# A change to a kernel

A Trainium2 kernel in raw Bass. Each change is traced through the code before it is run; then its result is given, and at the end why.

## The inputs

The reference program's inputs, by name, type and shape:

~~~text
x: float32 [16, 512, 256]
adj: float32 [16, 512, 512]
L0_gnn_W1: float32 [256, 256]
L0_gnn_a_src1: float32 [8, 32]
L0_gnn_a_dst1: float32 [8, 32]
L0_gnn_g1: float32 [256]
L0_gnn_b1: float32 [256]
L0_gnn_W2: float32 [256, 256]
L0_gnn_a_src2: float32 [1, 256]
L0_gnn_a_dst2: float32 [1, 256]
L0_gnn_g2: float32 [256]
L0_gnn_b2: float32 [256]
L1_gnn_W_q: float32 [256, 256]
L1_gnn_b_q: float32 [256]
L1_gnn_W_k: float32 [256, 256]
L1_gnn_b_k: float32 [256]
L1_gnn_W_v: float32 [256, 256]
L1_gnn_b_v: float32 [256]
L1_gnn_w_g: float32 [512]
L1_gnn_b_g: float32 []
~~~

## The kernel

This version passes the check below. Parts that the changes do not touch are left out, as marked.

~~~python
from contextlib import ExitStack
import concourse.bass as bass
from concourse import mybir
F32 = mybir.dt.float32
F32R = mybir.dt.float32r
ALU = mybir.AluOpType
ACT = mybir.ActivationFunctionType
AX_X = mybir.AxisListType.X
P = 128
START = 3
class Batch:
    def __init__(self, register, shift=0):
        self.register, self.shift = register, shift
    def count(self, per_batch, more=0):
        return self.register * per_batch + (self.shift * per_batch + more + START)
class Banks:
    def __init__(self, fills, size, filled, emptied):
        self.fills, self.size, self.filled, self.emptied = fills, size, filled, emptied
# ... lines 19 to 28 left out
    def wait_filled(self, eng, b, key):
        eng.wait_ge(self.filled, self.fill_count(b, key))
    def wait_emptied(self, eng, b, key):
        eng.wait_ge(self.emptied[self.by[key]], self.empty_count(b, key))
    def wait_free(self, pe, b, key):
# ... lines 34 to 36 left out
        else:
            last = max(m for m in range(len(self.fills)) if m % self.size == self.bank(key))
            later = [engine for _, engine in self.fills[last:]]
            pe.wait_ge(self.emptied[later[0]], b.count(self.total[later[0]], 1 - later.count(later[0])))
# ... lines 41 to 43 left out
):
    B, N, D = x.shape
    H, DH = a_src1.shape
    IT = N // P
    KT = D // P
    QUADS = H // 4
    HALF = DH // QUADS
    SCALE = float(DH) ** -0.5
# ... lines 52 to 62 left out
    with ExitStack() as ctx:
# ... lines 64 to 97 left out
        fc_cols = sb("fc_cols", [P, 2, IT, 64])
# ... lines 99 to 101 left out
        v2 = sb("v2", [P, IT, D + 2])
# ... lines 103 to 110 left out
        adj_t = sb("adj_t", [P, IT, N])
# ... lines 112 to 114 left out
        qk_f32 = sb("qk_f32", [P, KT, N])
        out_rows = qk_f32[:].rearrange("p k (c d) -> p (k c) d", d=D)
        normed_1 = out_rows
        q_hi = sb("q_hi", [P, KT, N], F32R)
        q_lo = sb("q_lo", [P, KT, N], F32R)
        k_hi = sb("k_hi", [P, KT, N], F32R)
        k_lo = sb("k_lo", [P, KT, N], F32R)
        ac_f32 = sb("ac_f32", [64, N])
        ac_parts = sb("ac_parts", [P, N], F32R)
        ac_hi, ac_lo = ac_parts[0:64, :], ac_parts[64:P, :]
# ... lines 125 to 177 left out
        parts_split = counted("parts_split")
# ... lines 179 to 187 left out
        front_fills = [(("feat", 0, m), "act") for m in range(KT)] + [(("st", 0), "act")] \
            + [(("exp_t", jt), "act") for jt in range(IT)] + [(("cols", 0), "act")] \
            + [(("g", h), "act") for h in range(4)] + [(("h", 0, n), "vec") for n in range(2)] \
            + [(("g", h), "act") for h in range(4, H)]
# ... lines 192 to 199 stand in the diff
        def max_fills(heads):
            return [(("max", h, it), "vec") for h in heads for it in range(IT)]
        def score_fills(steps):
            return [(("score", n, g), "act") for n in steps for g in range(4)]
# ... lines 204 to 206 left out
        Bb = Banks(
            [(("feat", m), "act") for m in range(KT)] + [(("q", m), "act") for m in range(KT)]
            + [(("k", m), "act") for m in range(KT)] + [(("ac",), "act")] + [(("v", n), "vec") for n in range(2)]
            + MAX_AND_SCORES
            + [(("den",), "vec")] + [(("back", n), "vec") for n in range(2)],
            2, counted("b_filled"), {"act": counted("b_emptied_act"), "vec": counted("b_emptied_vec")})
        def bank_a(ring, key):
            return ring_a[:, ring.bank(key), :]
        def bank_b(key):
            return ring_b[:, Bb.bank(key), :]
        def as_rows(bank):
            return bank.rearrange("p (t d) -> p t d", d=D)
# ... lines 219 to 248 left out
        def _(sp):
            for s in loop_sems:
                sp.sem_inc(s, START)
            for dst, src in weight_loads:
                sp.dma_start(dst, src, allow_slow_non_contiguous=True).then_inc(weights_loaded, 16)
            sp.dma_start(adj_rows[:], adj_tiles[0]).then_inc(adj_loaded, 16)
            sp.dma_start(x_rows[:], x_tiles[0]).then_inc(x_loaded, 16)
            sp.wait_ge(consts_made, CONSTS)
            for dst, src in late_loads:
                sp.dma_start(dst, src, allow_slow_non_contiguous=True).then_inc(weights_loaded, 16)
            q_raw, k_raw = q_stack[:].bitcast(F32), k_stack[:].bitcast(F32)
            sp.dma_start(k_raw[96:98, :, :], ones_row.unsqueeze(1).broadcast_to((2, H, N))).then_inc(stack_consts, 16)
            sp.dma_start(q_raw[98:100, :, :], ones_row.unsqueeze(1).broadcast_to((2, H, N))).then_inc(stack_consts, 16)
            for n in range(N // P):
                sp.dma_start(k_raw[104:104 + H, :, n * P:(n + 1) * P], minus_head_f32).then_inc(stack_consts, 16)
            def load_x(b, n):
                sp.wait_ge(x2_ready, b.count(IT // 2, IT // 2))
                sp.dma_start(x_rows[:], x_tiles[n]).then_inc(x_loaded, 16)
            def load_adj(n):
                sp.dma_start(adj_rows[:], adj_tiles[n]).then_inc(adj_loaded, 16)
            def load_adj_again(b, after, n):
                sp.wait_ge(exp_adj_ready, after.count(IT, IT))
                sp.dma_start(adj_rows[:], adj_tiles[n]).then_inc(adj_loaded_again, 16)
            def stacks(b):
                for name, rows, parts in (("q", q_raw, (q_hi, q_hi)), ("k", k_raw, (k_hi, None, k_hi))):
                    Bb.wait_emptied(sp, b, (name, KT - 1))
# ... lines 275 to 281 stand in the diff
                                                     (k_raw, ac_hi, 32), (k_raw, ac_lo, 32))):
                    sp.dma_start(rows[96 + n:97 + n, :, :],
                                 part[r:r + 1, :].bitcast(F32).unsqueeze(1).broadcast_to((1, H, N))
                                 ).then_inc(stacks_loaded, 16)
            def move(rows, n, part):
                for g in range(4):
                    sp.dma_start(rows[32 * n:32 * n + 32, g:H:4, :],
                                 part[32 * g:32 * g + 32, :, :].bitcast(F32)).then_inc(stacks_loaded, 16)
            def maxima(b, q):
                Bb.wait_emptied(sp, b, ("max_t", q))
                sp.dma_start(q_raw[104 + 4 * q:108 + 4 * q, 4 * q:4 * q + 4, :],
                             max_t[:, q, :].bitcast(F32).unsqueeze(1).broadcast_to((4, 4, N))
                             ).then_inc(max_loaded, 16)
            def store(b, n):
                sp.wait_ge(out_ready, b.count(IT // 2, IT // 2))
                sp.dma_start(out_tiles[n], out_rows).then_inc(stored, 16)
            sp.wait_ge(exp_adj_ready, Batch(0).count(IT, IT))
# ... lines 299 to 301 left out
            def round_of(n, a, b, into, again, source):
                A.wait_filled(sp, b, ("adj_t", IT - 1))
# ... lines 304 to 317 left out
            sp.wait_ge(stored, 16 * B + START)
        @block.gpsimd
        def _(pool):
# ... lines 321 to 327 left out
            pool.affine_select(out=select_f32, in_=select_f32, compare_op=ALU.not_equal, fill=1.0, base=-64,
                               pattern=[[-1, H], [0, P]], channel_multiplier=1).then_inc(consts_made, 1)
            pool.affine_select(out=minus_head_f32, in_=minus_head_f32, compare_op=ALU.not_equal, fill=-1.0,
                               base=0, pattern=[[-1, H], [0, P]], channel_multiplier=1).then_inc(consts_made, 1)
# ... lines 332 to 334 left out
            pool.affine_select(out=select_f32, in_=select_f32, compare_op=ALU.not_equal, fill=1.0, base=-96,
                               pattern=[[-1, H], [0, P]], channel_multiplier=1).then_inc(consts_made, 1)
            for n, rows in enumerate((q_stack, k_stack)):
                pool.wait_ge(consts_made, 16 + n)
                pool.memset(rows[96:P, :, :].bitcast(F32), 0.0).then_inc(consts_made, 1)
            pool.wait_ge(consts_made, CONSTS)
            def inverse_deviation(b, layer):
# ... lines 342 to 347 stand in the diff
                jt = STEPS[n][1]
                pool.tensor_tensor(p, p, adj_t[:, jt:jt + 1, :].broadcast_to((P, 4, N)),
                                   ALU.mult).then_inc(probs_b_pool, 1)
            def first(a, n):
                inverse_deviation(a, 0)
# ... lines 353 to 363 stand in the diff
        @block.scalar
        def _(act):
            act.wait_ge(weights_loaded, 16 * N_WEIGHT_LOADS)
            act.mul(qk_bias[:, 2, :], qk_bias[:, 0, :], SCALE).then_inc(scaled_bias, 1)
            act.wait_ge(scaled_bias, 1)
            b_done = Bb.emptied["act"]
            def a_features(ring, r, layer):
                for m in range(KT):
                    key = ("feat", layer, m)
                    ring.wait_filled(act, r, key)
                    nc.scalar.activation((feat_b, feat_a)[layer][:, m, :], bank_a(ring, key), ACT.Identity,
                                         bias=gb[:, 2 * layer + 1, m:m + 1],
                                         scale=gb[:, 2 * layer, m:m + 1]).then_inc(ring.emptied["act"], 1)
            def exp_adjacency(b, before):
                act.wait_ge(adj_max_ready, b.count(IT, IT))
                if before is not None:
                    act.wait_ge(probs_a_used, before.count(A_PROBS, NS))
                for it in range(IT):
                    nc.scalar.activation(exp_adj[:, it, :], adj_rows[:, it, :], ACT.Exp,
                                         bias=neg_adj_max[:, it:it + 1]).then_inc(exp_adj_ready, 1)
            def exp_adjacency_turned(ring, r, b):
                act.wait_ge(probs_a_ready, b.count(A_PROBS))
                for jt in range(IT):
                    ring.wait_filled(act, r, ("exp_t", jt))
                    nc.scalar.activation(exp_adj_t[:, jt, :], bank_a(ring, ("exp_t", jt)),
                                         ACT.Copy).then_inc(ring.emptied["act"], 1)
            def factor_rows(ring, r, b, layer):
                heads = H if layer == 0 else 1
                act.wait_ge(t_max_ready, b.count(2, layer + 1))
                bank = bank_a(ring, ("st", layer))
                nc.scalar.activation(fc_rows[64:64 + heads, :], bank[0:heads, :], ACT.Exp,
                                     bias=t_max[0:heads, 2:3], scale=1.0 - SLOPE)
                nc.scalar.activation(g_hl[64:64 + heads, :], bank[0:heads, :], ACT.Exp,
                                     bias=t_max[0:heads, 2:3], scale=1.0 - SLOPE).then_inc(exp_rows_ready, 1)
                nc.scalar.activation(fc_rows[0:heads, :], bank[32:32 + heads, :], ACT.Exp,
                                     bias=t_max[32:32 + heads, 1:2])
                nc.scalar.activation(fc_rows[32:32 + heads, :], bank[32:32 + heads, :], ACT.Exp,
                                     bias=t_max[32:32 + heads, 2:3], scale=-(1.0 - SLOPE)).then_inc(ring.emptied["act"], 1)
            def factor_columns(ring, r, layer):
                ring.wait_filled(act, r, ("cols", layer))
                nc.scalar.activation(fc_cols[:, layer, :, :],
                                     bank_a(ring, ("cols", layer)).rearrange("p (t c) -> p t c", c=P)[:, :, 0:64],
                                     ACT.Copy).then_inc(ring.emptied["act"], 1)
            def g_everywhere(ring, r, h):
                ring.wait_filled(act, r, ("g", h))
                nc.scalar.activation(g_all[:, h, :], bank_a(ring, ("g", h)), ACT.Copy).then_inc(ring.emptied["act"], 1)
# ... lines 410 to 415 stand in the diff
                nc.scalar.activation(num_a[:, q, :], heads_a[:, 0, :], ACT.Copy).then_inc(heads_a_emptied, 1)
                if last:
                    nc.scalar.activation(den_a[:], heads_a[:, 1, :], ACT.Copy).then_inc(heads_a_emptied, 1)
            def keep_x3(b):
                act.wait_ge(out_ready, b.count(IT // 2))
                act.wait_ge(rows2_emptied, b.count(IT, IT))
                nc.scalar.activation(x3[:], x2[:], ACT.Copy).then_inc(x3_ready, 1)
            def adjacency_turned(b, multiplied):
# ... lines 424 to 426 left out
                for jt in range(IT):
                    A.wait_filled(act, b, ("adj_t", jt))
                    nc.scalar.activation(adj_t[:, jt, :], bank_a(A, ("adj_t", jt)), ACT.Copy,
                                         bias=ADJ_EPS).then_inc(A.emptied["act"], 1)
            def b_features(b):
                for m in range(KT):
                    Bb.wait_filled(act, b, ("feat", m))
                    nc.scalar.activation(feat_b[:, m, :], bank_b(("feat", m)), ACT.Copy).then_inc(b_done, 1)
            def q_or_k(b, name):
                high, bias, scale = (q_hi, 2, SCALE) if name == "q" else (k_hi, 1, 1.0)
                if name == "q":
# ... lines 438 to 444 stand in the diff
                                         bias=qk_bias[:, bias, m:m + 1], scale=scale)
                    nc.scalar.activation(high[:, m, :], bank_b((name, m)), ACT.Identity,
                                         bias=qk_bias[:, bias, m:m + 1], scale=scale).then_inc(b_done, 1)
            def gate_rows(b):
                Bb.wait_filled(act, b, ("ac",))
                nc.scalar.activation(ac_f32[:], bank_b(("ac",))[0:64, :], ACT.Identity, bias=bg[:])
                nc.scalar.activation(ac_hi, bank_b(("ac",))[0:64, :], ACT.Identity, bias=bg[:]).then_inc(b_done, 1)
            def maxima(b, q):
                act.wait_ge(max_loaded, b.count(16 * QUADS))
                Bb.wait_filled(act, b, ("max_t", q))
                nc.scalar.activation(max_t[:, q, :], bank_b(("max_t", q))[0:4, :], ACT.Copy).then_inc(b_done, 1)
            def exp_scores(b, n):
# ... lines 457 to 460 left out
                for g in range(4):
                    Bb.wait_filled(act, b, ("score", n, g))
                    nc.scalar.activation(probs_b[:, n % B_BUFS, g, :], bank_b(("score", n, g)),
                                         ACT.Exp).then_inc(b_done, 1)
            def b_heads(b, q):
                act.wait_ge(probs_b_used, b.count(NS, (q + 1) * IT))
# ... lines 467 to 480 stand in the diff
                keep_x3(b)
# ... lines 482 to 506 stand in the diff
                for h in range(4):
                    g_everywhere(A, a, h)
                maxima(b, 0)
                exp_scores(b, 0)
                for h in range(4, H):
                    g_everywhere(A, a, h)
# ... lines 513 to 524 left out
            def last(b):
                b_front(b)
# ... lines 527 to 538 left out
        def _(dve):
# ... lines 540 to 547 left out
            for layer, (w, wa, heads) in enumerate(((w1, wa1, H), (w2, wa2, 1))):
                for side in range(2):
                    for k in range(KT):
                        if n > 0:
                            dve.wait_ge(wa_ready, n)
                        nc.vector.tensor_tensor(wa_tmp, w[:, k, :], a_rows[:, 2 * layer + side, :],
                                                ALU.mult).then_inc(wa_products, 1)
# ... lines 555 to 559 left out
            a_done, b_done = A.emptied["vec"], Bb.emptied["vec"]
            def layer_norm(b, layer):
                rows = x_rows if layer == 0 else x2
                if layer == 0:
                    dve.wait_ge(x_loaded, b.count(16, 16))
                for it in range(IT):
                    ins = nc.vector.bn_stats(stats[:, it, :], rows[:, it, :])
                ins.then_inc(stats_ready, 1)
                dve.wait_ge(stats_ready, b.count(2, layer + 1))
                nc.vector.memset(spare[:], 0.0)
                for it in range(IT):
                    ins = nc.vector.bn_aggr(mean_var[:, it, :], stats[:, it, :])
                ins.then_inc(mean_ready, 1)
                dve.wait_ge(mean_ready, b.count(2, layer + 1))
                nc.vector.tensor_scalar(var_eps[:, layer, :], mean_var[:, :, 1], LN_EPS, None,
                                        ALU.add).then_inc(var_ready, 1)
            def normalise(b, layer):
                rows, normal = ((x_rows, normed_1), (x2, normed))[layer]
                dve.wait_ge(rstd_ready, b.count(2, layer + 1))
                for it in range(IT):
                    nc.vector.tensor_scalar(normal[:, it, :], rows[:, it, :], mean_var[:, it, 0:1],
                                            rstd[:, layer, it:it + 1], ALU.subtract,
                                            ALU.mult).then_inc(normed_ready, 1)
# ... lines 583 to 588 left out
            def target_maximum(ring, r, b, layer):
# ... lines 590 to 597 left out
                nc.vector.tensor_scalar(t_max[0:heads, 2:3], t_max[32:32 + heads, 0:1], 1.0 - SLOPE, None,
                                        ALU.mult).then_inc(t_max_ready, 1)
            def g_low_part(b, layer):
                heads = H if layer == 0 else 1
                dve.wait_ge(exp_rows_ready, b.count(2, layer + 1))
                nc.vector.tensor_tensor(g_hl[96:96 + heads, :], fc_rows[64:64 + heads, :],
                                        g_hl[64:64 + heads, :].bitcast(F32), ALU.subtract).then_inc(g_split, 1)
            def values_1(ring, r):
                ring.wait_emptied(dve, r, ("cols", 0))
# ... lines 607 to 611 left out
                for n in range(2):
                    ring.wait_filled(dve, r, ("h", 0, n))
                    nc.vector.tensor_tensor(v1[:, 2 * n:2 * n + 2, :, :], as_heads(as_rows(bank_a(ring, ("h", 0, n)))),
                                            c[:, 2 * n:2 * n + 2, :, :].broadcast_to((P, 2, H, DH)),
                                            ALU.mult).then_inc(ring.emptied["vec"], 1)
            def weights_1(ring, r, b, n):
# ... lines 618 to 624 left out
                for g in range(4):
                    h = 4 * q + g
                    ins = nc.vector.scalar_tensor_tensor(
                        probs_a[:, n % A_BUFS, g, :], g_all[:, h, :], fc_cols[:, 0, jt, 32 + h:33 + h],
                        exp_adj_t[:, jt, :], ALU.max, ALU.mult)
                ins.then_inc(probs_a_ready, 1)
# ... lines 631 to 636 left out
            def normalised_rows(ring, b, n, bank, recip, into, done):
                ring.wait_filled(dve, b, ("back", n))
                nc.vector.tensor_tensor(as_heads(into[:, 2 * n:2 * n + 2, :]), as_heads(as_rows(bank)),
                                        recip[:, 2 * n:2 * n + 2, :, :].rearrange("p t q g -> p t (q g)").unsqueeze(3)
                                        .broadcast_to((P, 2, H, DH)), ALU.mult).then_inc(done, 1)
            def first_layer_rows(b):
                heads_reciprocal(A, b, bank_a(A, ("den",)), recip_a, a_done)
                dve.wait_ge(x3_ready, b.count(1))
                for n in range(2):
                    rows = slice(2 * n, 2 * n + 2)
                    normalised_rows(A, b, n, bank_a(A, ("back", n)), recip_a, x2, a_done)
                    A.wait_emptied(dve, b, ("back", n))
# ... lines 649 to 665 stand in the diff
                for jt in range(IT):
                    ins = nc.vector.scalar_tensor_tensor(
                        probs_a[:, NS % A_BUFS, jt, :], g_2[:], fc_cols[:, 1, jt, 32:33],
                        exp_adj_t[:, jt, :], ALU.max, ALU.mult)
                ins.then_inc(probs_a_ready, 1)
            def second_layer_rows(b, it):
                if it < IT - 1:
                    dve.wait_ge(rows2_filled, b.count(IT - 1, it + 1))
                else:
                    dve.wait_ge(probs_a_used, b.count(A_PROBS, A_PROBS))
                nc.vector.reciprocal(recip_2[:, it:it + 1], heads_a[:, it % 2, D:D + 1]).then_inc(recip_2_ready, 1)
# ... lines 677 to 695 stand in the diff
                    nc.vector.tensor_tensor(v3[:, 2 * n:2 * n + 2, :], as_rows(bank_b(("v", n))),
                                            bv[:].unsqueeze(1).broadcast_to((P, 2, D)), ALU.add).then_inc(b_done, 1)
            def maxima(b, h, tiles=range(IT)):
                for it in tiles:
                    Bb.wait_filled(dve, b, ("max", h, it))
                    nc.vector.tensor_reduce(row_max[:, it, h:h + 1], bank_b(("max", h, it)),
                                            AX_X, ALU.max).then_inc(b_done, 1)
            def multiply(b, n):
                Bb.wait_emptied(dve, b, ("score", n, 3))
                p = probs_b[:, n % B_BUFS, :, :]
                jt = STEPS[n][1]
                nc.vector.tensor_tensor(p, p, adj_t[:, jt:jt + 1, :].broadcast_to((P, 4, N)),
                                        ALU.mult).then_inc(probs_b_vec, 1)
            def attention_rows(b):
                heads_reciprocal(Bb, b, bank_b(("den",)), recip_b, b_done)
                for n in range(2):
                    rows = slice(2 * n, 2 * n + 2)
                    normalised_rows(Bb, b, n, bank_b(("back", n)), recip_b, out_rows, b_done)
                    Bb.wait_emptied(dve, b, ("back", n))
                    nc.vector.tensor_tensor(out_rows[:, rows, :], out_rows[:, rows, :], x3[:, rows, :],
                                            ALU.add).then_inc(out_ready, 1)
            def first(a, n):
                for it in range(IT):
                    adjacency_maxima(a, it)
                layer_norm(a, 0)
                normalise(a, 0)
                target_maximum(A0, a, a, 0)
                g_low_part(a, 0)
                values_1(A0, a)
                for s in range(NS):
                    weights_1(A0, a, a, s)
                first_layer_rows(a)
                layer_norm(a, 1)
                for it in range(IT):
                    adjacency_maxima(n, it)
# ... lines 731 to 738 stand in the diff
                target_maximum(A, a, n, 0)
                g_low_part(n, 0)
                for it in range(IT):
                    second_layer_rows(a, it)
                values_1(A, a)
                for s in range(AHEAD):
                    weights_1(A, a, n, s)
            def pair(n, a, b):
# ... lines 747 to 772 stand in the diff
                maxima(b, 2, (0, 1))
                second_layer_rows(a, 1)
                maxima(b, 2, (2, 3))
                second_layer_rows(a, 2)
# ... lines 777 to 789 left out
                weights_1(A, a, n, 4)
                multiply(b, 6)
                weights_1(A, a, n, 5)
# ... lines 793 to 800 stand in the diff
                for n in DVE_STEPS:
                    multiply(b, n)
                attention_rows(b)
            loop(dve, first, pair, last)
        @block.tensor
        def _(pe):
# ... lines 807 to 812 left out
            def a_features(ring, r, b, layer):
                for m in range(KT):
                    ring.wait_free(pe, r, ("feat", layer, m))
                    for it in range(IT):
                        if m == 0:
                            pe.wait_ge(normed_ready, b.count(2 * IT, layer * IT + it + 1))
                        mm = turn(bank_a(ring, ("feat", layer, m)), (normed_1, normed)[layer], m, it)
                    mm.then_inc(ring.filled, 1)
            def source_and_target(ring, r, layer):
                ring.wait_free(pe, r, ("st", layer))
                wa = wa1 if layer == 0 else wa2
                for k in range(KT):
                    ring.wait_emptied(pe, r, ("feat", layer, k))
                    mm = nc.tensor.matmul(bank_a(ring, ("st", layer))[0:64, :], wa[:, k, :],
                                          (feat_b, feat_a)[layer][:, k, :],
                                          start=(k == 0), stop=(k == KT - 1))
                mm.then_inc(ring.filled, 1)
            def turn_exp_adjacency(ring, r, b):
                for jt in range(IT):
                    ring.wait_free(pe, r, ("exp_t", jt))
                    for it in range(IT):
                        if jt == 0:
                            pe.wait_ge(exp_adj_ready, b.count(IT, it + 1))
                        mm = turn(bank_a(ring, ("exp_t", jt)), exp_adj, jt, it)
                    mm.then_inc(ring.filled, 1)
            def factor_columns(ring, r, layer):
                ring.wait_free(pe, r, ("cols", layer))
                ring.wait_emptied(pe, r, ("st", layer))
                for jt in range(IT):
                    mm = nc.tensor.transpose(bank_a(ring, ("cols", layer))[:, P * jt:P * jt + P],
                                             fc_rows[:, jt * P:(jt + 1) * P], ident[:])
                mm.then_inc(ring.filled, 1)
            def rows_times(ring, r, key, bank, features, w, n):
                ring.wait_free(pe, r, key)
                for t in range(2):
                    for k in range(KT):
                        it = 2 * n + t
                        mm = nc.tensor.matmul(as_rows(bank)[:, t, :], features[:, k, it * P:(it + 1) * P],
                                              w[:, k, :], start=(k == 0), stop=(k == KT - 1))
                mm.then_inc(ring.filled, 1)
# ... lines 853 to 860 stand in the diff
                if h == 0:
                    pe.wait_ge(g_split, b.count(2, 1))
                nc.tensor.matmul(bank_a(ring, ("g", h)), select_head[:, h, :], g_hl[:], start=True,
                                 stop=True).then_inc(ring.filled, 1)
            def g_everywhere_2(b):
                A.wait_free(pe, b, ("g2",))
                pe.wait_ge(g_split, b.count(2, 2))
                nc.tensor.matmul(bank_a(A, ("g2",)), select_head[:, 0, :], g_hl[:], start=True,
# ... lines 869 to 888 left out
            def a_step(ring, r, b, n):
                a_numerators(ring, r, b, n)
                a_denominators(n)
            def turn_back(ring, b, bank_of, numerators, denominators):
# ... lines 893 to 897 left out
                for n in range(2):
                    ring.wait_free(pe, b, ("back", n))
                    for t in range(2):
                        for q in range(QUADS):
                            it = 2 * n + t
                            mm = nc.tensor.transpose(as_rows(bank_of(("back", n)))[:, t, q * P:(q + 1) * P],
                                                     numerators[:, q, it * P:(it + 1) * P], ident[:])
                    mm.then_inc(ring.filled, 1)
            def a_back(b):
                pe.wait_ge(heads_a_emptied, b.count(QUADS + 1, QUADS + 1))
                turn_back(A, b, lambda key: bank_a(A, key), num_a, den_a)
# ... lines 909 to 914 stand in the diff
                    for jt in range(IT):
                        mm = nc.tensor.matmul(heads_a[:, it % 2, 0:D + 2],
                                              probs_a[:, NS % A_BUFS, jt, it * P:(it + 1) * P],
                                              v2[:, jt, :], start=(jt == 0), stop=(jt == IT - 1))
                    mm.then_inc(rows2_filled if it < IT - 1 else probs_a_used, 1)
            def turn_adjacency(b):
                pe.wait_ge(adj_loaded_again, b.count(16, 16))
                for jt in range(IT):
                    A.wait_free(pe, b, ("adj_t", jt))
                    for it in range(IT):
                        mm = turn(bank_a(A, ("adj_t", jt)), adj_rows, jt, it)
                    mm.then_inc(A.filled, 1)
            def b_features(b):
                for m in range(KT):
                    Bb.wait_free(pe, b, ("feat", m))
                    for it in range(IT):
                        if m == 0:
                            pe.wait_ge(rows2_emptied, b.count(IT, it + 1))
                        mm = turn(bank_b(("feat", m)), x2, m, it)
                    mm.then_inc(Bb.filled, 1)
            def queries_or_keys(b, name, w):
                if name == "q":
                    for k in range(KT):
                        Bb.wait_emptied(pe, b, ("feat", k))
                for m in range(KT):
                    Bb.wait_free(pe, b, (name, m))
# ... lines 941 to 943 left out
                    mm.then_inc(Bb.filled, 1)
            def gates(b):
                Bb.wait_free(pe, b, ("ac",))
                for k in range(KT):
                    mm = nc.tensor.matmul(bank_b(("ac",))[0:64, :], wg[:, k, :], feat_b[:, k, :],
                                          start=(k == 0), stop=(k == KT - 1))
                mm.then_inc(Bb.filled, 1)
# ... lines 951 to 953 left out
            def maxima(b, h, tiles=range(IT)):
                if h == 0 and 0 in tiles:
                    pe.wait_ge(stacks_loaded, b.count(16 * STACK_DMAS, 16 * STACK_DMAS))
                for it in tiles:
                    Bb.wait_free(pe, b, ("max", h, it))
                    nc.tensor.matmul(bank_b(("max", h, it)), q_stack[0:104, h, it * P:(it + 1) * P],
                                     k_stack[0:104, h, :], start=True, stop=True).then_inc(Bb.filled, 1)
            def turn_maxima(b, q):
                Bb.wait_emptied(pe, b, ("max", 4 * q + 3, IT - 1))
                Bb.wait_free(pe, b, ("max_t", q))
# ... lines 964 to 966 left out
                mm.then_inc(Bb.filled, 1)
            def scores(b, n, heads=range(4)):
# ... lines 969 to 971 left out
                for g in heads:
                    Bb.wait_free(pe, b, ("score", n, g))
                    nc.tensor.matmul(bank_b(("score", n, g)), k_stack[:, 4 * q + g, jt * P:(jt + 1) * P],
                                     q_stack[:, 4 * q + g, :], start=True, stop=True).then_inc(Bb.filled, 1)
            def b_numerators(b, n):
                if n == 0:
                    pe.wait_ge(heads_b_emptied, b.count(QUADS + 1))
                    Bb.wait_emptied(pe, b, ("v", 1))
# ... lines 980 to 993 left out
            def b_back(b):
                pe.wait_ge(heads_b_emptied, b.count(QUADS + 1, QUADS + 1))
                turn_back(Bb, b, bank_b, num_b, den_b)
            def front(ring, r, n):
                a_features(ring, r, n, 0)
                source_and_target(ring, r, 0)
                turn_exp_adjacency(ring, r, n)
                factor_columns(ring, r, 0)
                for h in range(4):
                    g_everywhere(ring, r, n, h)
                values_1(ring, r)
                for h in range(4, H):
                    g_everywhere(ring, r, n, h)
            def first(a, n):
                front(A0, a, a)
                A0.wait_emptied(pe, a, ("g", H - 1))
                for s in range(NS):
                    a_step(A0, a, a, s)
# ... lines 1012 to 1021 stand in the diff
                factor_columns(A, a, 0)
                for h in range(4):
                    g_everywhere(A, a, n, h)
                values_1(A, a)
                for h in range(4, H):
                    g_everywhere(A, a, n, h)
                for s in range(AHEAD):
                    a_step(A, a, n, s)
                turn_adjacency(a)
            def pair(n, a, b):
# ... lines 1032 to 1053 stand in the diff
                turn_exp_adjacency(A, a, n)
                maxima(b, 2, (2, 3))
                second_layer(a, (2,))
                factor_columns(A, a, 0)
                maxima(b, 3, (0, 1))
                second_layer(a, (3,))
                g_everywhere(A, a, n, 0)
                g_everywhere(A, a, n, 1)
                maxima(b, 3, (2, 3))
                g_everywhere(A, a, n, 2)
                g_everywhere(A, a, n, 3)
# ... lines 1065 to 1070 left out
                g_everywhere(A, a, n, 4)
                g_everywhere(A, a, n, 5)
# ... lines 1073 to 1165 left out
~~~

## The check

Each version is built for the chip and then run in the instruction-level simulator with its race detector on. The run must end, and the outputs must be finite and agree with the reference within bounds. A version can fail by a data race, a semaphore race, a deadlock, NaN or inf, wrong values, a read of memory that it has not written, or a refusal by the build. The simulator fills memory that was never written with NaN and refuses most reads of bytes that still belong to an earlier tile.

## Change 1, to the kernel above

~~~diff
--- before.py
+++ after.py
@@ -192,8 +192,8 @@
         A = Banks(
             [(("den",), "vec")] + [(("back", n), "vec") for n in range(2)]
             + [(("feat", 1, m), "act") for m in range(KT)] + [(("st", 1), "act")]
-            + [(("h", 1, n), "vec") for n in range(2)] + [(("cols", 1), "act"), (("g2",), "act")]
-            + front_fills + [(("adj_t", jt), "act") for jt in range(IT)],
+            + [(("cols", 1), "act"), (("g2",), "act")] + front_fills[:KT] + [(("h", 1, n), "act") for n in range(2)]
+            + front_fills[KT:] + [(("adj_t", jt), "act") for jt in range(IT)],
             2, counted("a_filled"), {"act": counted("a_emptied_act"), "vec": counted("a_emptied_vec")})
         A0 = Banks(front_fills, 2, counted("first_filled"),
                    {"act": counted("first_emptied_act"), "vec": counted("first_emptied_vec")})
@@ -275,7 +275,7 @@
                     for n, part in enumerate(parts):
                         if part is not None:
                             move(rows, n, part)
-                sp.wait_ge(parts_split, b.count(2, 2))
+                sp.wait_ge(parts_split, b.count(3, 3))
                 move(q_raw, 2, q_lo)
                 move(k_raw, 1, k_lo)
                 for n, (rows, part, r) in enumerate(((q_raw, ac_hi, 0), (q_raw, ac_lo, 0),
@@ -342,6 +342,17 @@
                 pool.wait_ge(var_ready, b.count(2, layer + 1))
                 pool.tensor_tensor(rstd[:, layer, :], var_eps[:, layer, :], minus_half[:],
                                    ALU.pow).then_inc(rstd_ready, 1)
+            def split(b):
+                for n, (name, high, low) in enumerate((("q", q_hi, q_lo), ("k", k_hi, k_lo))):
+                    for m in range(KT):
+                        Bb.wait_emptied(pool, b, (name, m))
+                        ins = pool.tensor_tensor(low[:, m, :], qk_f32[:, m, :], high[:, m, :].bitcast(F32),
+                                                 ALU.subtract)
+                    ins.then_inc(parts_split, 1)
+                pool.wait_ge(parts_split, b.count(3, 2))
+                Bb.wait_emptied(pool, b, ("ac",))
+                pool.tensor_tensor(ac_lo, ac_f32[:], ac_hi.bitcast(F32), ALU.subtract).then_inc(parts_split, 1)
+                pool.wait_ge(parts_split, b.count(3, 3))
             def multiply(b, n):
                 Bb.wait_emptied(pool, b, ("score", n, 3))
                 p = probs_b[:, n % B_BUFS, :, :]
@@ -353,11 +364,13 @@
                 inverse_deviation(a, 1)
                 inverse_deviation(n, 0)
             def pair(n, a, b):
+                split(b)
                 inverse_deviation(a, 1)
                 inverse_deviation(n, 0)
                 for s in POOL_STEPS:
                     multiply(b, s)
             def last(b):
+                split(b)
                 for n in POOL_STEPS:
                     multiply(b, n)
             loop(pool, first, pair, last)
@@ -410,6 +423,14 @@
             def g_everywhere_2(b):
                 A.wait_filled(act, b, ("g2",))
                 nc.scalar.activation(g_2[:], bank_a(A, ("g2",)), ACT.Copy).then_inc(A.emptied["act"], 1)
+            def values_2(b):
+                for n in range(2):
+                    A.wait_filled(act, b, ("h", 1, n))
+                    for t in range(2):
+                        it = 2 * n + t
+                        ins = nc.scalar.activation(v2[:, it, 0:D], as_rows(bank_a(A, ("h", 1, n)))[:, t, :],
+                                                   ACT.Identity, scale=fc_cols[:, 1, it, 0:1])
+                    ins.then_inc(A.emptied["act"], 1)
             def a_heads(b, q):
                 act.wait_ge(probs_a_used, b.count(A_PROBS, (q + 1) * IT))
                 last = q == QUADS - 1
@@ -438,7 +459,7 @@
                     act.wait_ge(stacks_loaded, b.count(16 * STACK_DMAS))
                     act.wait_ge(stored, b.count(16))
                 else:
-                    act.wait_ge(parts_split, b.count(2, 1))
+                    act.wait_ge(parts_split, b.count(3, 1))
                 for m in range(KT):
                     Bb.wait_filled(act, b, (name, m))
                     nc.scalar.activation(qk_f32[:, m, :], bank_b((name, m)), ACT.Identity,
@@ -467,14 +488,6 @@
                 nc.scalar.activation(num_b[:, q, :], heads_b[:, 0, :], ACT.Copy).then_inc(heads_b_emptied, 1)
                 if q == QUADS - 1:
                     nc.scalar.activation(den_b, heads_b[:, 1, :], ACT.Copy).then_inc(heads_b_emptied, 1)
-            def front(ring, r, n, before):
-                exp_adjacency(n, before)
-                a_features(ring, r, 0)
-                factor_rows(ring, r, n, 0)
-                exp_adjacency_turned(ring, r, n)
-                factor_columns(ring, r, 0)
-                for h in range(H):
-                    g_everywhere(ring, r, h)
             def b_front(b):
                 b_features(b)
                 q_or_k(b, "q")
@@ -482,25 +495,43 @@
                 q_or_k(b, "k")
                 gate_rows(b)
             def first(a, n):
-                front(A0, a, a, None)
+                exp_adjacency(a, None)
+                a_features(A0, a, 0)
+                factor_rows(A0, a, a, 0)
+                exp_adjacency_turned(A0, a, a)
+                factor_columns(A0, a, 0)
+                for h in range(H):
+                    g_everywhere(A0, a, h)
                 a_heads(a, 0)
                 a_heads(a, 1)
                 a_features(A, a, 1)
+                exp_adjacency(n, a)
                 factor_rows(A, a, a, 1)
                 factor_columns(A, a, 1)
                 g_everywhere_2(a)
-                front(A, a, n, a)
+                a_features(A, a, 0)
+                values_2(a)
+                factor_rows(A, a, n, 0)
+                exp_adjacency_turned(A, a, n)
+                factor_columns(A, a, 0)
+                for h in range(H):
+                    g_everywhere(A, a, h)
                 a_heads(n, 0)
                 adjacency_turned(a, None)
             def pair(n, a, b):
-                b_front(b)
+                b_features(b)
+                q_or_k(b, "q")
+                keep_x3(b)
                 a_heads(a, 1)
+                q_or_k(b, "k")
+                gate_rows(b)
                 exp_adjacency(n, a)
                 a_features(A, a, 1)
                 factor_rows(A, a, a, 1)
                 factor_columns(A, a, 1)
                 g_everywhere_2(a)
                 a_features(A, a, 0)
+                values_2(a)
                 factor_rows(A, a, n, 0)
                 exp_adjacency_turned(A, a, n)
                 factor_columns(A, a, 0)
@@ -649,17 +680,9 @@
                     nc.vector.tensor_tensor(x2[:, rows, :], x2[:, rows, :], x_rows[:, rows, :],
                                             ALU.add).then_inc(x2_ready, 1)
                 dve.wait_ge(x2_ready, b.count(IT // 2, IT // 2))
-            def values_2(b):
+            def weights_of_c_2(b):
                 A.wait_emptied(dve, b, ("cols", 1))
-                A.wait_emptied(dve, b, ("h", 1, 1))
                 nc.vector.tensor_copy(v2[:, :, D:D + 2], fc_cols[:, 1, :, 0:1].broadcast_to((P, IT, 2)))
-                nc.vector.tensor_tensor(v2[:, :, 0:D], v2[:, :, 0:D],
-                                        fc_cols[:, 1, :, 0:1].broadcast_to((P, IT, D)), ALU.mult)
-            def raw_values_2(b):
-                for n in range(2):
-                    A.wait_filled(dve, b, ("h", 1, n))
-                    nc.vector.tensor_copy(v2[:, 2 * n:2 * n + 2, 0:D],
-                                          as_rows(bank_a(A, ("h", 1, n)))).then_inc(a_done, 1)
             def weights_2(b):
                 A.wait_emptied(dve, b, ("g2",))
                 dve.wait_ge(probs_a_used, b.count(A_PROBS, NS))
@@ -677,19 +700,6 @@
                 dve.wait_ge(recip_2_ready, b.count(IT, it + 1))
                 nc.vector.scalar_tensor_tensor(x2[:, it, :], heads_a[:, it % 2, 0:D], recip_2[:, it:it + 1],
                                                x2[:, it, :], ALU.mult, ALU.add).then_inc(rows2_emptied, 1)
-            def low_parts(b, name, high, low):
-                for m in range(KT):
-                    Bb.wait_emptied(dve, b, (name, m))
-                    ins = nc.vector.tensor_tensor(low[:, m, :], qk_f32[:, m, :], high[:, m, :].bitcast(F32),
-                                                  ALU.subtract)
-                return ins
-            def split_q(b):
-                low_parts(b, "q", q_hi, q_lo).then_inc(parts_split, 1)
-            def split_k_and_gates(b):
-                low_parts(b, "k", k_hi, k_lo)
-                Bb.wait_emptied(dve, b, ("ac",))
-                nc.vector.tensor_tensor(ac_lo, ac_f32[:], ac_hi.bitcast(F32),
-                                        ALU.subtract).then_inc(parts_split, 1)
             def values_3(b):
                 for n in range(2):
                     Bb.wait_filled(dve, b, ("v", n))
@@ -731,8 +741,7 @@
                 normalise(a, 1)
                 target_maximum(A, a, a, 1)
                 g_low_part(a, 1)
-                raw_values_2(a)
-                values_2(a)
+                weights_of_c_2(a)
                 weights_2(a)
                 layer_norm(n, 0)
                 normalise(n, 0)
@@ -747,26 +756,22 @@
                 def weights(s):
                     weights_1(A, b, a, s)
                 weights(6)
-                split_q(b)
                 weights(7)
-                split_k_and_gates(b)
                 for it in range(IT):
                     adjacency_maxima(n, it)
                 first_layer_rows(a)
+                layer_norm(a, 1)
                 values_3(b)
-                layer_norm(a, 1)
-                maxima(b, 0, (0, 1))
                 normalise(a, 1)
                 layer_norm(n, 0)
-                maxima(b, 0, (2, 3))
                 normalise(n, 0)
                 target_maximum(A, a, a, 1)
-                maxima(b, 1, (0, 1))
+                maxima(b, 0, (0, 1))
                 g_low_part(a, 1)
-                raw_values_2(a)
-                values_2(a)
+                maxima(b, 0, (2, 3))
+                weights_of_c_2(a)
                 weights_2(a)
-                maxima(b, 1, (2, 3))
+                maxima(b, 1)
                 target_maximum(A, a, n, 0)
                 second_layer_rows(a, 0)
                 g_low_part(n, 0)
@@ -793,8 +798,6 @@
                 multiply(b, 7)
                 attention_rows(b)
             def last(b):
-                split_q(b)
-                split_k_and_gates(b)
                 values_3(b)
                 for h in range(H):
                     maxima(b, h)
@@ -853,8 +856,8 @@
             def values_1(ring, r, halves=(0, 1)):
                 for n in halves:
                     rows_times(ring, r, ("h", 0, n), bank_a(ring, ("h", 0, n)), feat_b, w1, n)
-            def values_2(b):
-                for n in range(2):
+            def values_2(b, halves=(0, 1)):
+                for n in halves:
                     rows_times(A, b, ("h", 1, n), bank_a(A, ("h", 1, n)), feat_a, w2, n)
             def g_everywhere(ring, r, b, h):
                 ring.wait_free(pe, r, ("g", h))
@@ -909,6 +912,7 @@
             def second_layer(b, tiles=range(IT)):
                 if 0 in tiles:
                     pe.wait_ge(probs_a_ready, b.count(A_PROBS, A_PROBS))
+                    A.wait_emptied(pe, b, ("h", 1, 1))
                 for it in tiles:
                     if it >= 2:
                         pe.wait_ge(rows2_emptied, b.count(IT, it - 1))
@@ -1012,10 +1016,10 @@
                 a_back(a)
                 a_features(A, a, a, 1)
                 source_and_target(A, a, 1)
-                values_2(a)
                 factor_columns(A, a, 1)
                 g_everywhere_2(a)
                 a_features(A, a, n, 0)
+                values_2(a)
                 source_and_target(A, a, 0)
                 turn_exp_adjacency(A, a, n)
                 second_layer(a)
@@ -1032,22 +1036,23 @@
                 b_features(b)
                 queries_or_keys(b, "q", wq)
                 a_step(A, b, a, 6)
+                a_step(A, b, a, 7)
                 queries_or_keys(b, "k", wk)
-                a_step(A, b, a, 7)
+                a_back(a)
                 gates(b)
-                a_back(a)
                 values_3(b)
+                a_features(A, a, a, 1)
+                source_and_target(A, a, 1)
                 maxima(b, 0, (0, 1))
-                a_features(A, a, a, 1)
-                maxima(b, 0, (2, 3))
-                source_and_target(A, a, 1)
-                maxima(b, 1, (0, 1))
-                values_2(a)
                 factor_columns(A, a, 1)
                 g_everywhere_2(a)
                 a_features(A, a, n, 0)
+                maxima(b, 0, (2, 3))
+                values_2(a, (0,))
+                maxima(b, 1, (0, 1))
+                values_2(a, (1,))
+                source_and_target(A, a, 0)
                 maxima(b, 1, (2, 3))
-                source_and_target(A, a, 0)
                 second_layer(a, (0,))
                 maxima(b, 2, (0, 1))
                 second_layer(a, (1,))
~~~

### Trace

1. Hunks in diff order.
 - Ring `A`: fills become den, back 0-1, feat1, st1, cols1, g2, feat0, h1 0-1, st0, exp_t and so on; h1 is emptied by "act".
 - SP `stacks`: waits for `parts_split` 3,3.
 - Pool: new `split(b)` over `q_lo`, `k_lo`, `ac_lo`, three increments, called first in `pair` and `last`.
 - ACT: new `values_2`, writing `v2[:, it, 0:D]`; k waits for count(3, 1); `front` is inlined; `exp_adjacency(n, a)` is earlier in `first`; `a_heads(a, 1)` precedes k.
 - DVE: `values_2` shrinks to `weights_of_c_2`; the splits go; `pair` is reordered.
 - PE: `values_2` takes halves and moves after feat0; `second_layer` waits for h1; gates move after `a_back`.

2. Ring order. `a_heads(a, 0)`, `a_heads(a, 1)` and `dve` slices of two tiles fit KT = 2, IT = 4, QUADS = 2, H = 8. Indices: den 0, back 1-2, feat1 3-4, st1 5, cols1 6, g2 7, feat0 8-9, h1 10-11, st0 12, exp_t 13-16, cols0 17, g 18-21, h0 22-23, g 24-27, adj_t 28-31. The total is 32, as before, so bank parity across batches holds.
 PE in `first` fills feat1, st1, cols1, g2, feat0, h1, st0, exp_t: same order. PE in `pair` interleaves only ring `Bb` fills and `second_layer`. ACT empties feat1, st1, cols1, g2, feat0, h1, st0: same order. DVE keeps only den, back and h0. No increment of the new order is misattributed.

3. Is `v2` complete before `second_layer`? Columns 0:D come from ACT, the last activation carrying `.then_inc(A.emptied["act"], 1)`, and PE has `A.wait_emptied(pe, b, ("h", 1, 1))`. The ScalarE queue is strict FIFO, and the increment for half 0 precedes that of half 1. Columns D:D+2 come from DVE `tensor_copy`, ahead of `weights_2`, whose increment PE awaits by `probs_a_ready`. Both parts are covered.
 Overwrite of the previous batch's `v2`: ACT waits for h1 filled, which PE signals after the earlier `second_layer`; the Trainium skill's TensorE page has matmuls complete in program order. Closed.

4. Does ACT read `fc_cols[:, 1, it, 0:1]` too soon after writing it itself? A pointer `scale` needs a wait, not just queue order. Fill 10 needs bank 0, last held by fill 8 (feat0, m=0), emptied by ACT after cols1 on the same semaphore. PE waits for that in `ring.wait_free(pe, r, key)`, then fills; ACT waits with `A.wait_filled(act, b, ("h", 1, n))`. The round trip through PE covers the cols1 increment. The scale is [P, 1] and per-partition, and `a_features` already passes such a scale. The product is the same h times c. Closed.

5. `values_2` on PE is later: is `feat_a` still intact? `(feat_b, feat_a)[layer]` sends layer 0 to `feat_b`, so feat0 does not touch `feat_a`. Writing `feat_b` in `pair` follows gates and `values_3` on PE, since ACT waits for feat0 filled.

6. `parts_split`. Per batch: q (1), k (2), ac (3), all from Pool. ACT waits for 1 before overwriting `qk_f32` with k; the k increment cannot come until ACT has emptied k. SP waits for 3. The next batch's first increment needs q emptied, which ACT does after `stacks_loaded`, itself after SP's wait. No other increment can meet these waits. The lo buffers are protected from the earlier DMAs by the same `stacks_loaded` wait, as Pool waits for q emptied.

7. `qk_f32` is aliased: `normed_1 = out_rows`. DVE `normalise(n, 0)` writes it, and formerly DVE itself did the splits. Does it now race with Pool's reads? `split` ends with `pool.wait_ge(parts_split, b.count(3, 3))`; only then does `inverse_deviation(n, 0)` raise `rstd_ready`, and DVE has `dve.wait_ge(rstd_ready, b.count(2, layer + 1))`. Pool had waited for k emptied, so ACT's writes are ordered too. In `last`, `attention_rows` depends on scores, which depend on stacks, which depend on count 3. Closed.

8. Pool operands. All are SBUF, so the PSUM ban is not touched. Subtracting `ac_hi` (partitions 0-63) from `ac_f32` into `ac_lo` (64-127) shifts partitions on Pool. The GPSIMD page of the Trainium skill gives core k its 16 partitions for ordinary compute and states no rule on inputs and output starting apart; this is a residual doubt rather than a shown fault. The data come from ACT behind `Bb.wait_emptied(pool, b, ("ac",))`, so no stale cross-core read arises. Writes for m=0 and m=1 are disjoint, and each core works through them in order.

9. Deadlock in `pair`. PE: b_features, q, steps 6 and 7, k, `a_back`, gates, v. DVE issues weights 6 and 7 first. ACT does q, `keep_x3`, then `a_heads(a, 1)`, which needs step 7: before k on PE. k needs Pool's q split only. `a_back` needs `heads_a_emptied`, given before ACT's k.
 back 1 needs den emptied by DVE, after `adjacency_maxima(n, it)`, so gates now depend on the adjacency load of n. If SP ran `stacks(b)` before that load there would be a cycle. The lines after `A.wait_filled(sp, b, ("adj_t", IT - 1))` are left out; that wait is the one that frees `adj_rows`, but the order is not shown.

10. Continue. DVE `values_3`, after `layer_norm(a, 1)`, needs PE v, issued before PE's feat1. Pool needs ac, emptied after gates; then `rstd` for a,1 and n,0. PE feat1 and st1, then max 0 (0,1); DVE `target_maximum`, max 0 (0,1), `g_low_part`. ACT factor rows, cols1; PE g2 after g_split. PE feat0, max 0 (2,3), h1 0, max 1 (0,1), h1 1, st0, max 1 (2,3). st0 needs h1 0 emptied by ACT. DVE `weights_2` needs only g2 emptied and steps done. DVE `maxima(b, 1)` matches PE, then `target_maximum` for n. No cycle.

11. `first`: `exp_adjacency(n, a)` needs DVE's adjacency maxima, which precede `normalise(a, 1)`, and ACT's feat1 already depends on that. `exp_adj_t` still waits for all A_PROBS of a. PE feat0 needs `normalise(n, 0)`, after `weights_2`, which needs g2 emptied: ACT does that before feat0. Closed.

12. Forecast: no fault follows from printed lines. The riskiest new access is Pool's read of `qk_f32` beside DVE's `normalise(n, 0)`, closed by the final `parts_split` wait ahead of `rstd_ready`. Doubts left are the hidden SP order and Pool's partition shift. A pass is expected.

Verdict before the run: it passes the check (chance of passing: 77 in 100).

### Result

The version passed the check.

## Why change 1 passed

A near version failed with a data race:

~~~text
RaceCondition: Serialization hazard (Pool instruction with Q7 core 4 writing SBUF partitions 64-79 then Pool instruction with Q7 core 0 writing SBUF partitions 64-79): the earlier instruction is Pool instruction #30 and engine Pool is only synchronized with Pool instructions through #28 when the current instruction issues; two Q7 cores both reading, or both writing, the same 16 SBUF partitions at the same time can corrupt data and hang the Pool engine (seen on trn2 hardware). Make the Pool engine wait for the earlier instruction's completion before it issues the current one.
Earlier instruction:
[cut]
~~~

From that version to this one:

~~~diff
--- before.py
+++ after.py
@@ -276,5 +276,5 @@
                         if part is not None:
                             move(rows, n, part)
-                sp.wait_ge(parts_split, b.count(2, 2))
+                sp.wait_ge(parts_split, b.count(3, 3))
                 move(q_raw, 2, q_lo)
                 move(k_raw, 1, k_lo)
@@ -349,8 +349,9 @@
                         ins = pool.tensor_tensor(low[:, m, :], qk_f32[:, m, :], high[:, m, :].bitcast(F32),
                                                  ALU.subtract)
-                    if n == 0:
-                        ins.then_inc(parts_split, 1)
+                    ins.then_inc(parts_split, 1)
+                pool.wait_ge(parts_split, b.count(3, 2))
                 Bb.wait_emptied(pool, b, ("ac",))
                 pool.tensor_tensor(ac_lo, ac_f32[:], ac_hi.bitcast(F32), ALU.subtract).then_inc(parts_split, 1)
+                pool.wait_ge(parts_split, b.count(3, 3))
             def multiply(b, n):
                 Bb.wait_emptied(pool, b, ("score", n, 3))
@@ -459,5 +460,5 @@
                     act.wait_ge(stored, b.count(16))
                 else:
-                    act.wait_ge(parts_split, b.count(2, 1))
+                    act.wait_ge(parts_split, b.count(3, 1))
                 for m in range(KT):
                     Bb.wait_filled(act, b, (name, m))
~~~

The weak place is the last Pool instruction of `split`. The subtractions into `low[:, m, :]` span all 128 partitions, so Q7 core 4 handles 64-79. `ac_lo` is `ac_parts[64:P, :]`; cores are counted from the operand's start, so there core 0 writes 64-79. The tensors differ, but two cores would use the same 16 partitions. The message gives the deciding rule: the Pool engine must wait for the earlier instruction. The GPSIMD page states that consecutive Pool instructions are no barrier between cores.

Here every `n` ends with `ins.then_inc(parts_split, 1)`, and `pool.wait_ge(parts_split, b.count(3, 2))` stands before the `ac_lo` write. In that loop the near version signalled only `if n == 0`; it had no such wait before `ac_lo` and failed with core 4 then core 0. Pool was synchronized through #28, which fits the q half known through ACT's wait; #30 is likely the last `k_lo` subtraction, as the message's operands are cut.

`pool.wait_ge(parts_split, b.count(3, 3))` guards the reverse change, from `ac_lo` to the next Pool instruction. Removing that wait alone was not run. The kernel before the change did these subtractions on DVE, so no Q7 cores took part.

The trace in hindsight. The forecast was right, but the main risk was not closed. Step 8 came closest, noting that `ac_lo` shifts to 64-127, then left it as "a residual doubt rather than a shown fault". It never quoted the wait for count 2. Step 12 is false in "The riskiest new access is Pool's read of `qk_f32`": it is the Pool write of `ac_lo`, where core 0 meets core 4 on partitions 64-79. Step 7 used the wait for count 3 only for the alias. The ring recount (32 fills, h1 at 10 and 11) and the three `parts_split` increments hold. Step 9 rested on left-out SP lines; the pass settles that doubt about a cycle. The shifted operand raised no complaint in the simulator; the chip was not run.

To carry over. When work moves to Pool, compare the start partitions of consecutive Pool instructions, even on different tensors; where different Q7 cores would touch the same 16 partitions, look for a Pool wait on the earlier instruction's completion, both on entering and on leaving the shifted range.
